# A change to a kernel

A Trainium2 kernel in Tile for eight cores. Each change is traced through the code before it is run; then its result is given, and at the end why.

## The inputs

From the reference program:

~~~python
kernel_name = 'mk_prb_d1_jaxref_r8_52eec8'
~~~

The reference program's inputs, by name, type and shape, before any split over the cores:

~~~text
L0_attn_x: bfloat16 [8, 1024, 128]
L0_attn_W_qkv: bfloat16 [128, 384]
L0_attn_W_o: bfloat16 [128, 128]
L0_ffn_centroids: bfloat16 [8, 128]
L0_ffn_ln_g: bfloat16 [8, 128]
L0_ffn_ln_b: bfloat16 [8, 128]
L0_ffn_w1: bfloat16 [8, 512, 128]
L0_ffn_b1: bfloat16 [8, 512]
L0_ffn_w2: bfloat16 [8, 128, 512]
L0_ffn_b2: bfloat16 [8, 128]
~~~

## The kernel

This version passes the check below.

~~~python
import numpy as np
import ml_dtypes
from contextlib import ExitStack
from concourse import mybir
import concourse.bass as bass
from concourse.libnrt import PhysicalAddress, get_dma_mask_from_physical, logical_to_physical_core_id
BF = mybir.dt.bfloat16
F16 = mybir.dt.float16
F32 = mybir.dt.float32
ALU = mybir.AluOpType
ACT = mybir.ActivationFunctionType
AX = mybir.AxisListType
ET = mybir.EngineType
ALLC = ("core_a", "core_b", "hbm")
EPS = 1e-5
CAP = 64
def input_shard_spec():
    return {
        "L0_attn_x": (ALLC, None, None),
        "L0_ffn_ln_g": (ALLC, None),
        "L0_ffn_ln_b": (ALLC, None),
        "L0_ffn_w1": (ALLC, None, None),
        "L0_ffn_b1": (ALLC, None),
        "L0_ffn_w2": (ALLC, None, None),
    }
def _consts():
    p = np.arange(128)
    tri = (p[:, None] < p[None, :]).astype(np.float64)
    cm = (np.arange(32)[None, :] >= (p % 32)[:, None]).astype(np.float64)
    gm = (((p // 8) % 4)[:, None] == (np.arange(32) // 8)[None, :]).astype(np.float64)
    hm = (((p // 8) % 4)[:, None] == np.arange(4)[None, :]).astype(np.float64)
    e64 = np.tile(64.0 * np.arange(8), 8)[None, :].repeat(128, 0)
    prio = np.tile(8.0 - np.arange(8), 8)[None, :].repeat(128, 0)
    return np.concatenate([tri, cm, gm, hm, e64, prio], 1).astype(ml_dtypes.bfloat16)
def kernel(tc, ins, outs):
    nc = tc.nc
    out = outs[0]
    V, S, G, T = nc.vector, nc.scalar, nc.gpsimd, nc.tensor
    c2_np = _consts()
    c2_d = nc.inline_tensor(c2_np, name="cst")
    groups = [list(range(8))]
    with ExitStack() as stack:
        sb = stack.enter_context(tc.sbuf_pool(name="sb", bufs=1))
        dp = stack.enter_context(tc.tile_pool(name="dp", bufs=1, space=bass.MemoryType.DRAM))
        psp = stack.enter_context(tc.psum_pool(name="psp", bufs=1))
        def pa(dt=F32, n=512):
            return psp.tile([128, n], dt, name="pa", tag="pa", bufs=5)
        def pf(dt=F32, n=512):
            return psp.tile([128, n], dt, name="pf", tag="pf", bufs=3)
        def sbt(shape, dt, name):
            return sb.tile(shape, dt, name=name)
        wl1 = sbt([128, 8, 512], BF, "wl1")
        wl2 = sbt([128, 8, 512], BF, "wl2")
        land = [sbt([128, 7, 2, 128], BF, f"land{k}") for k in range(4)]
        cc = stack.enter_context(tc.collective(
            replica_groups=groups, shared_outs=[wl1[:], wl2[:]] + [t[:] for t in land], sems=6))
        stack.enter_context(tc.manual_schedule(engines={ET.PE, ET.Activation, ET.DVE, ET.Pool}))
        x = sbt([128, 8, 128], BF, "x")
        xr = ins["L0_attn_x"][0].rearrange("(b p) d -> p b d", p=128)
        wq = sbt([128, 3, 128], BF, "wq")
        cent = sbt([8, 128], BF, "cent")
        w1 = sbt([128, 4, 128], BF, "w1")
        lg = sbt([128, 1], BF, "lg")
        lb = sbt([128, 1], BF, "lb")
        c2 = sbt([128, c2_np.shape[1]], BF, "c2")
        b1 = sbt([1, 512], BF, "b1")
        w2 = sbt([128, 512], BF, "w2")
        b2 = sbt([128, 4, 128], BF, "b2")
        xp = sbt([128, 4, 2, 128], BF, "xp")
        wo = sbt([128, 128], BF, "wo")
        S.preload_act_table_set("natural_log_exp_and_others")
        nc.sync.dma_start(out=x[:, 0:4, :], in_=xr[:, 0:4, :])
        nc.sync.dma_start(out=x[:, 4:8, :], in_=xr[:, 4:8, :])
        nc.sync.dma_start(out=wq[:], in_=ins["L0_attn_W_qkv"][:, :].rearrange("d (t n) -> d t n", t=3))
        nc.sync.dma_start(out=cent[:], in_=ins["L0_ffn_centroids"][:, :])
        nc.sync.dma_start(out=w1[:], in_=ins["L0_ffn_w1"][0].rearrange("(p c) d -> p c d", c=4))
        nc.sync.dma_start(out=lg[:], in_=ins["L0_ffn_ln_g"][:, :].rearrange("o d -> d o"))
        nc.sync.dma_start(out=lb[:], in_=ins["L0_ffn_ln_b"][:, :].rearrange("o d -> d o"))
        nc.sync.dma_start(out=c2[:], in_=c2_d[:, :])
        nc.sync.dma_start(out=b1[:], in_=ins["L0_ffn_b1"][:, :])
        nc.sync.dma_start(out=w2[:], in_=ins["L0_ffn_w2"][0])
        nc.sync.dma_start(out=wo[:], in_=ins["L0_attn_W_o"][:, :])
        b2r = ins["L0_ffn_b2"][:, :].rearrange("(q h) d -> h q d", h=2)
        for h in range(2):
            nc.sync.dma_start(out=b2[64 * h:64 * h + 64], in_=b2r[h:h + 1].broadcast_to([64, 4, 128]))
        nc.sync.dma_start(out=xp[:], in_=ins["L0_attn_x"][0].rearrange("(k p t) d -> p k t d", p=128, t=2))
        tri, cm, gm = c2[:, 0:128], c2[:, 128:160], c2[:, 160:192]
        e64, prio = c2[:, 196:260], c2[:, 260:324]
        ones = sbt([128, 128], BF, "ones")
        V.memset(ones[:], 1.0)
        ident = sbt([128, 128], BF, "ident")
        G.affine_select(out=ident[:], in_=ones[:], pattern=[[-1, 128]], compare_op=ALU.is_equal, fill=0.0, base=0, channel_multiplier=1)
        eps1 = sbt([128, 1], F32, "eps1")
        V.memset(eps1[:], EPS)
        A = sbt([128, 128], BF, "A")
        cen = sbt([128, 128], BF, "cen")
        V.tensor_scalar(cen[:], ident[:], -1.0 / 128, None, ALU.add)
        iot = sbt([128, 512], F16, "iot")
        G.iota(iot[:], pattern=[[1, 512]], base=0, channel_multiplier=0, allow_small_or_imprecise_dtypes=True)
        sidx = sbt([128, 4], F32, "sidx")
        G.iota(sidx[:], pattern=[[128, 4]], base=0, channel_multiplier=1, allow_small_or_imprecise_dtypes=True)
        vm = sbt([128, 3, 8, 128], BF, "vm")
        V.memset(vm[:, 0:2].rearrange("p j b n -> p (j b n)").bitcast(F32), 0.0)
        kx = sbt([128, 32, 4, 32], BF, "kx")
        vx = sbt([128, 32, 128], BF, "vx")
        G.memset(vx[:].rearrange("p c n -> p (c n)").bitcast(F32), 0.0)
        Sf = sbt([128, 32, 128], BF, "Sf")
        G.memset(Sf[:].rearrange("p c n -> p (c n)").bitcast(F32), 0.0)
        xT = sbt([128, 1024], BF, "xT")
        st = sbt([128, 8, 6], F32, "st")
        mv = sbt([128, 8, 2], F32, "mv")
        mu = mv[:, :, 0]
        var = mv[:, :, 1]
        wc = sbt([128, 3, 128], BF, "wc")
        wks = sbt([128, 16], F32, "wks")
        cT = sbt([128, 8], BF, "cT")
        w1t = sbt([128, 512], BF, "w1t")
        h_ps = pf()
        for _ in range(28):
            T.matmul(h_ps[:, 0:80], ones[:], ones[:, 0:80], start=True, stop=True)
        for h in range(2):
            xt_ps = pa(BF, 512)
            for b in range(4):
                T.transpose(xt_ps[:, 128 * b:128 * b + 128], x[:, 4 * h + b, :], ident[:])
            S.copy(xT[:, 512 * h:512 * h + 512], xt_ps[:])
        wk_ps = pf(F32, 128)
        T.matmul(wk_ps[:], cen[:], wq[:, 1, :], start=True, stop=True)
        ct_ps = pf(BF, 8)
        T.transpose(ct_ps[:], cent[:], ident[0:8, 0:8])
        wm_ps = pa(F32, 256)
        T.matmul(wm_ps[:], cen[:], wq[:, 0:3:2, :], start=True, stop=True)
        wt_ps = pf(BF, 1024)
        for c in range(4):
            T.transpose(wt_ps[:, 128 * c:128 * c + 128], w1[:, c, :], ident[:])
        wk3 = wk_ps[:].rearrange("p (h e) -> p h e", e=8)
        for b in range(6):
            V.bn_stats(st[:, b, :], x[:, b, :])
        V.tensor_reduce(wks[:], wk3, axis=AX.X, op=ALU.add)
        V.bn_stats(st[:, 6, :], x[:, 6, :])
        V.scalar_tensor_tensor(wc[:, 0, :].rearrange("p (h e) -> p h e", e=8),
                               wks[:].unsqueeze(2).broadcast_to([128, 16, 8]), -0.125, wk3, ALU.mult, ALU.add)
        V.bn_stats(st[:, 7, :], x[:, 7, :])
        for b in range(8):
            V.bn_aggr(mv[:, b, :], st[:, b, :])
        S.copy(cT[:], ct_ps[:])
        S.copy(wc[:, 1:3, :].rearrange("p t n -> p (t n)"), wm_ps[:])
        S.copy(w1t[:], wt_ps[:, 0:512])
        lnv = sbt([128, 8], F32, "lnv")
        sa = sbt([128, 8, 3], F32, "sa")
        nm1, r1p, r1 = sa[:, :, 0], sa[:, :, 1], sa[:, :, 2]
        al = sbt([128, 8], F32, "al")[:]
        r1sq = sbt([128, 8], F32, "r1sq")
        S.activation(lnv[:], var, ACT.Ln, bias=eps1[:])
        S.activation(r1sq[:], lnv[:], ACT.Exp, scale=-1.0)
        lgf = sbt([128, 1], F32, "lgf")
        G.tensor_copy(lgf[:], lg[:])
        G.tensor_scalar(A[:], ident[:], lgf[:], None, ALU.mult)
        G.tensor_scalar(A[0:1, :], ones[0:1, :], lgf[0:1, :], -1.0, ALU.mult, ALU.mult)
        G.tensor_copy(A[:, 0:1], lb[:])
        hm = sbt([128, 4], F32, "hm")
        G.tensor_copy(hm[:], c2[:, 192:196])
        qT = sbt([128, 1024], BF, "qT")
        v = sbt([128, 8, 128], BF, "v")
        kn = sbt([128, 8, 128], BF, "kn")
        ssq = sbt([128, 128], F32, "ssq")
        sq = sbt([128, 1024], BF, "sq")
        kk_ps = [pa() for _ in range(2)]
        af_ps = pf(F32, 72)
        def kmm(h):
            for b in range(4):
                T.matmul(kk_ps[h][:, 128 * b:128 * b + 128], xT[:, 512 * h + 128 * b:512 * h + 128 * b + 128], wc[:, 0, :], start=True, stop=True)
            S.square(sq[:, 512 * h:512 * h + 512], kk_ps[h][:])
        v_ps = []
        def vmm(h):
            v_ps.append(pa())
            for b in range(4):
                T.matmul(v_ps[h][:, 128 * b:128 * b + 128], xT[:, 512 * h + 128 * b:512 * h + 128 * b + 128], wc[:, 2, :], start=True, stop=True)
        T.matmul(af_ps[:, 64:72], ones[:], cT[:], start=True, stop=True)
        for b in range(8):
            T.matmul(af_ps[:, 8 * b:8 * b + 8], xT[:, 128 * b:128 * b + 128], cT[:], start=True, stop=True)
        kmm(0)
        S.activation(r1, lnv[:], ACT.Exp, scale=-0.5)
        kmm(1)
        vmm(0)
        def e3(t):
            return t.rearrange("p (b e) -> p b e", e=8)
        def be(t):
            return t.unsqueeze(2).broadcast_to([128, 8, 8])
        def h3(t):
            return t.rearrange("p (b h) -> p b h", h=16)
        def bh(t):
            return t.unsqueeze(2).broadcast_to([128, 8, 16])
        vv = sbt([128, 8], F32, "vv")
        r8 = sbt([128, 8], F32, "r8")
        aff = sbt([128, 64], F32, "aff")
        tmp = sbt([128, 64], F32, "tmp")
        mx = sbt([128, 8], F32, "mx")
        eq = sbt([128, 64], F32, "eq")
        m2 = sbt([128, 8], F32, "m2")
        oh = sbt([128, 64], BF, "oh")
        lim = sbt([128, 8], F32, "lim")
        lnv2 = sbt([128, 8], F32, "lnv2")
        r12 = sbt([128, 8], F32, "r12")
        nm2 = sbt([128, 8], F32, "nm2")
        xh = sbt([128, 8, 128], BF, "xh")
        def sumsq(i):
            V.tensor_reduce(ssq[:, 16 * i:16 * i + 16], sq[:, 128 * i:128 * i + 128].rearrange("p (h e) -> p h e", e=8), axis=AX.X, op=ALU.add)
        V.tensor_tensor(e3(tmp[:]), af_ps[:, 64:72].unsqueeze(1).broadcast_to([128, 8, 8]), be(mu), ALU.mult)
        V.tensor_tensor(vv[:], var, r1sq[:], ALU.mult)
        V.tensor_tensor(aff[:], af_ps[:, 0:64], tmp[:], ALU.subtract)
        V.tensor_scalar(r8[:], r1sq[:], 0.125, None, ALU.mult)
        V.tensor_reduce(mx[:], e3(aff[:]), axis=AX.X, op=ALU.max)
        sumsq(0)
        V.tensor_tensor(e3(eq[:]), e3(aff[:]), be(mx[:]), ALU.is_equal)
        sumsq(1)
        V.tensor_tensor(eq[:], eq[:], prio, ALU.mult)
        sumsq(2)
        S.activation(lnv2[:], vv[:], ACT.Ln, bias=eps1[:])
        V.tensor_tensor(lnv2[:], lnv2[:], lnv[:], ALU.add)
        V.tensor_reduce(m2[:], e3(eq[:]), axis=AX.X, op=ALU.max)
        V.tensor_tensor(al, mx[:], r1, ALU.mult)
        sumsq(3)
        V.tensor_tensor(e3(oh[:]), e3(eq[:]), be(m2[:]), ALU.is_equal)
        wf_ps = pf()
        T.matmul(wf_ps[:], A[:], w1t[:], start=True, stop=False)
        T.matmul(wf_ps[:], ident[0:1, :], b1[:].rearrange("o (p c) -> o c p", c=4), start=False, stop=True)
        q_ps = [pa() for _ in range(2)]
        def qmm(h):
            T.matmul(q_ps[h][:], wc[:, 1, :], xT[:, 512 * h:512 * h + 512], start=True, stop=True)
        qmm(0)
        cum_ps = pf(F32, 64)
        oh4 = oh[:].rearrange("p (g t e) -> p g t e", t=2, e=8)
        cum4 = cum_ps[:].rearrange("p (g t e) -> p g t e", t=2, e=8)
        T.matmul(cum4[:, :, 0, :], tri, oh4[:, :, 0, :], start=True, stop=False)
        T.matmul(cum4[:, :, 0, :], ones[0:1, :], e64[0:1, 0:32].rearrange("o (g e) -> o g e", e=8), start=False, stop=True)
        T.matmul(cum4[:, :, 1, :], tri, oh4[:, :, 1, :], start=True, stop=False)
        T.matmul(cum4[:, :, 1, :], ones[0:1, :], e64[0:1, 0:32].rearrange("o (g e) -> o g e", e=8), start=False, stop=False)
        T.matmul(cum4[:, :, 1, :], ones[:], oh4[:, :, 0, :], start=False, stop=True)
        sp = sbt([128, 2, 4, 3], F32, "sp")
        alp = sbt([128, 2, 4, 1], F32, "alp")
        xp2 = sbt([128, 4, 2, 128], F32, "xp2")
        def pair(src, dst, n, name):
            bounce = dp.tile([128, 8 * n], F32, name=name)
            nc.sync.dma_start(out=bounce[:], in_=src)
            br = bounce[:].rearrange("(q t) (k h s) -> h q t k s", t=2, h=2, s=n)
            def read():
                for h in range(2):
                    for t in range(2):
                        nc.sync.dma_start(out=dst[64 * h:64 * h + 64, t], in_=br[h, :, t])
            return read
        def xres(k, t, eng=S):
            sc, sh = sp[:, t, k, 1:2], sp[:, t, k, 0:1]
            if eng is S:
                S.activation(xp2[:, k, t, :], xp[:, k, t, :], ACT.Identity, bias=sh, scale=sc)
            else:
                eng.tensor_scalar(xp2[:, k, t, :], xp[:, k, t, :], sc, sh, ALU.mult, ALU.add)
        G.tensor_tensor(nm1, mu, r1, ALU.mult)
        G.tensor_scalar(r1p, r1, 1.0, None, ALU.add)
        G.tensor_scalar(nm1, nm1, -1.0, None, ALU.mult)
        G.memset(vm[:, 2].rearrange("p b n -> p (b n)").bitcast(F32), 0.0)
        sp_read = pair(sa[:].rearrange("p b s -> p (b s)"), sp, 3, "sbounce")
        sumsq(4)
        V.tensor_tensor(tmp[:], oh[:], e64, ALU.mult)
        sumsq(5)
        V.tensor_reduce(lim[:], e3(tmp[:]), axis=AX.X, op=ALU.add)
        S.copy(v[:, 0:4, :].rearrange("p b d -> p (b d)"), v_ps[0][:])
        S.activation(r12[:], lnv2[:], ACT.Exp, scale=-0.5)
        sumsq(6)
        V.tensor_scalar(lim[:], lim[:], CAP - 0.5, None, ALU.add)
        sumsq(7)
        V.scalar_tensor_tensor(nm2[:], mu, -1.0, r12[:], ALU.mult, ALU.mult)
        wp1 = sbt([128, 512], BF, "wp1")
        S.copy(wp1[:], wf_ps[:])
        cc.remote_dma_broadcast_einops(wl1[:], wp1[:], remote_sem=cc.sems[0], repeat="R p f -> S p R f")
        cc.wait_inc(cc.sems[0], 16, acquire=[wl1[:]])
        for b in range(4):
            G.tensor_scalar(xh[:, b, :], x[:, b, :], r12[:, b:b + 1], nm2[:, b:b + 1], ALU.mult, ALU.add)
        G.memset(xh[:, 0:4, 0:1], 1.0)
        S.copy(qT[:, 0:512], q_ps[0][:])
        vmm(1)
        S.copy(v[:, 4:8, :].rearrange("p b d -> p (b d)"), v_ps[1][:])
        for j in range(3):
            nc.sync.dma_start(out=vm[0:32 * j + 32, j, :, :], in_=v[0:32 * j + 32, :, :])
        qmm(1)
        w2t_ps = pf(BF, 1024)
        for c in range(4):
            T.transpose(w2t_ps[:, 128 * c:128 * c + 128], w2[:, c:512:4], ident[:])
        h_ps = pf()
        for _ in range(3):
            T.matmul(h_ps[:], xT[:, 0:128], xT[:, 0:512], start=True, stop=True)
        pos = sbt([128, 8], F32, "pos")
        posh = sbt([128, 8], F16, "posh")
        ovf = sbt([128, 8], BF, "ovf")
        P = sbt([128, 8, 512], BF, "P")
        def knorm(h):
            V.tensor_tensor(
                kn[:, 4 * h:4 * h + 4, :].rearrange("p b (h e) -> p (b h) e", e=8),
                kk_ps[h][:].rearrange("p (h e) -> p h e", e=8),
                ssq[:, 64 * h:64 * h + 64].unsqueeze(2).broadcast_to([128, 64, 8]), ALU.mult)
        def onehot(b, eng=V):
            eng.tensor_scalar(P[:, b, :], iot[:], pos[:, b:b + 1], None, ALU.is_equal)
        V.tensor_tensor(tmp[:], cum_ps[:], oh[:], ALU.mult)
        V.tensor_tensor(h3(ssq[:]), h3(ssq[:]), bh(r8[:]), ALU.mult)
        S.activation(ssq[:], ssq[:], ACT.Ln, bias=eps1[:])
        S.activation(ssq[:], ssq[:], ACT.Exp, scale=-0.5)
        S.activation(al, al, ACT.Exp, scale=-1.0)
        V.tensor_reduce(pos[:], e3(tmp[:]), axis=AX.X, op=ALU.add)
        V.tensor_tensor(ovf[:], pos[:], lim[:], ALU.is_ge)
        V.scalar_tensor_tensor(pos[:], ovf[:], 4096.0, pos[:], ALU.mult, ALU.add)
        for b in range(4):
            onehot(b)
        V.tensor_copy(posh[:], pos[:])
        prow = dp.tile([1, 1024], F16, name="prow")
        pb = sbt([128, 1024], F16, "pb")
        nc.sync.dma_start(out=prow[0].rearrange("(b p) -> p b", p=128), in_=posh[:])
        sp_read()
        nc.sync.dma_start(out=pb[:], in_=prow[:].broadcast_to([128, 1024]))
        V.tensor_tensor(h3(ssq[:]), h3(ssq[:]), bh(r1sq[:]), ALU.mult)
        knorm(0)
        knorm(1)
        V.tensor_scalar(al, al, 1.0, None, ALU.add)
        V.reciprocal(al, al)
        wp2 = sbt([128, 512], BF, "wp2")
        S.copy(wp2[:], w2t_ps[:, 0:512])
        for b in range(4, 8):
            G.tensor_scalar(xh[:, b, :], x[:, b, :], r12[:, b:b + 1], nm2[:, b:b + 1], ALU.mult, ALU.add)
        G.memset(xh[:, 4:8, 0:1], 1.0)
        cc.remote_dma_broadcast_einops(wl2[:], wp2[:], remote_sem=cc.sems[1], repeat="R p f -> S p R f")
        cc.wait_inc(cc.sems[1], 16, acquire=[wl2[:]])
        def vexp(i):
            for h in range(4):
                for j in range(4):
                    G.tensor_copy(
                        vx[32 * h:32 * h + 32].rearrange("s (b j) (g h d) -> s j b g h d", j=4, g=4, h=4)[:, j, 4 * i:4 * i + 4, :, h, :],
                        v[32 * j:32 * j + 32, 4 * i:4 * i + 4, :].rearrange("s b (g h d) -> s b g h d", g=4, h=4)[:, :, :, h, :])
        vexp(0)
        cnt = sbt([1, 8], F32, "cnt")
        flag = sbt([1, 1], F32, "flag")
        I32 = mybir.dt.int32
        over = [None]
        def count():
            n_ps = pf(F32, 8)
            T.matmul(n_ps[0:1, :], ones[:, 0:1], ovf[:], start=True, stop=True)
            S.activation(cnt[:], n_ps[0:1, :], ACT.Copy, accum_out=flag[:])
        def load():
            over[0] = nc.values_load(flag[:].bitcast(I32), engines=[ET.PE, ET.Activation, ET.DVE],
                                     skip_runtime_bounds_check_because="only compared with zero")
        PT = sbt([128, 4, 1024], BF, "PT")
        def ptr(h, eng=V):
            for q in range(4):
                eng.tensor_scalar(PT[:, q, 512 * h:512 * h + 512], pb[:, 512 * h:512 * h + 512], sidx[:, q:q + 1], None, ALU.is_equal)
        kT = sbt([128, 1024], BF, "kT")
        def kexp(i):
            for h in range(4):
                V.tensor_scalar(kx[:, 16 * i:16 * i + 16, h, :], kT[:, 512 * i:512 * i + 512].rearrange("p (c s) -> p c s", s=32), hm[:, h:h + 1], None, ALU.mult)
        def ktr(i):
            kt_ps = pa(BF, 512)
            for b in range(4):
                T.transpose(kt_ps[:, 128 * b:128 * b + 128], kn[:, 4 * i + b, :], ident[:])
            S.copy(kT[:, 512 * i:512 * i + 512], kt_ps[:])
        S.copy(qT[:, 512:1024], q_ps[1][:])
        xs = sbt([128, 8, 4, 64], BF, "xs")
        def dispatch(g):
            xs_ps = pf()
            for t in range(2):
                T.matmul(xs_ps[:], xh[:, 2 * g + t, :], P[:, 2 * g + t, :], start=(t == 0), stop=(t == 1))
            S.copy(xs[:, :, g, :], xs_ps[:].rearrange("p (e s) -> p e s", s=64))
        hT = sbt([128, 2, 8, 4, 128], BF, "hT")
        ys = sbt([128, 2, 2, 4, 128], BF, "ys")
        def up(i, e, eng, warm=0):
            h_ps = pf()
            for _ in range(warm):
                T.matmul(h_ps[:], xT[:, 0:128], xT[:, 0:512], start=True, stop=True)
            for f in range(4):
                T.matmul(h_ps[:, 128 * f:128 * f + 128], wl1[:, e, 128 * f:128 * f + 128],
                         xs[:, e, 2 * i:2 * i + 2, :].rearrange("p g s -> p (g s)"), start=True, stop=True)
            dst = hT[:, i, e, :, :].rearrange("p f s -> p (f s)")
            if eng is S:
                S.activation(dst, h_ps[:], ACT.Relu)
            else:
                V.tensor_scalar(dst, h_ps[:], 0.0, None, ALU.max)
        def down(i, g, mid=None, parts=1):
            n = 4 // parts
            y_ps = [pf(F32, 128 * n) for _ in range(parts)]
            for q in range(4):
                if mid and q == n:
                    mid()
                for f in range(4):
                    for t in range(2):
                        e = 2 * q + t
                        T.matmul(y_ps[q // n][64 * t:64 * t + 64, 128 * (q % n):128 * (q % n) + 128], hT[:, i, e, f, 64 * g:64 * g + 64],
                                 wl2[:, e, 128 * f:128 * f + 128], start=(q % n == 0 and f == 0), stop=(f == 3),
                                 tile_position=(0, 64 * t), skip_group_check=True)
            def fin(p=0):
                q = slice(n * p, n * p + n)
                V.tensor_tensor(ys[:, i, g, q, :], y_ps[p][:].rearrange("p (q d) -> p q d", q=n), b2[:, q, :], ALU.add)
            return fin
        b2w = sbt([1, 8, 128], BF, "b2w")
        nc.sync.dma_start(out=b2w[:], in_=ins["L0_ffn_b2"][:, :].unsqueeze(0))
        mk = sbt([128, 8, 8], F32, "mk")
        mp = sbt([128, 2, 4, 8], F32, "mp")
        xo = sbt([128, 256], BF, "xo")
        ho = sbt([128, 4, 256], BF, "ho")
        identf = sbt([128, 128], F32, "identf")
        def overflow():
            V.tensor_copy(identf[:], ident[:])
            V.tensor_tensor(mk[:], oh[:].rearrange("p (b e) -> p b e", e=8), be(ovf[:]), ALU.mult)
            V.tensor_tensor(mk[:], mk[:], be(al), ALU.mult)
            m_ps = pf(F32, 64)
            for t in range(2):
                for h in range(2):
                    T.matmul(m_ps[64 * h:64 * h + 64, 32 * t:32 * t + 32], identf[:, t::2], mk[:, h::2, :],
                             start=True, stop=True, tile_position=(0, 64 * h))
            V.tensor_copy(mp[:].rearrange("p t k e -> p (t k e)"), m_ps[:])
            for k in range(4):
                xo_ps = pf(BF, 256)
                for t in range(2):
                    T.transpose(xo_ps[:, 128 * t:128 * t + 128], xh[:, 2 * k + t, :], ident[:])
                S.copy(xo[:], xo_ps[:])
                for e in range(8):
                    for i in range(2):
                        o_ps = pf()
                        for f in range(2):
                            c = 256 * i + 128 * f
                            T.matmul(o_ps[:, 256 * f:256 * f + 256], wl1[:, e, c:c + 128], xo[:], start=True, stop=True)
                        S.activation(ho[:, 2 * i:2 * i + 2, :].rearrange("p f s -> p (f s)"), o_ps[:], ACT.Relu)
                    o_ps = pf(F32, 256)
                    for t in range(2):
                        T.matmul(o_ps[:, 128 * t:128 * t + 128], ones[0:1, :], b2w[0:1, e, :], start=True, stop=False)
                        for f in range(4):
                            T.matmul(o_ps[:, 128 * t:128 * t + 128], ho[:, f, t::2], wl2[:, e, 128 * f:128 * f + 128],
                                     start=False, stop=(f == 3))
                    for t in range(2):
                        base = (res if k < 2 else xp2)[:, k, t, :]
                        V.scalar_tensor_tensor(base, o_ps[:, 128 * t:128 * t + 128], mp[:, t, k, e:e + 1], base, ALU.mult, ALU.add)
        sc = sbt([128, 4, 32, 32], BF, "sc")
        sraw = sbt([128, 4, 512], BF, "sraw")
        cm3 = cm.unsqueeze(1).broadcast_to([128, 16, 32])
        def scores(h):
            s_ps = [pa() for _ in range(4)]
            for c in range(16):
                cx = 16 * h + c
                for g in range(4):
                    pr = slice(32 * g, 32 * g + 32)
                    T.matmul(s_ps[g][:, 32 * c:32 * c + 32], kx[pr, cx, :, :].rearrange("p h s -> p (h s)"),
                             qT[pr, 32 * cx:32 * cx + 32], start=True, stop=True, tile_position=(32 * g, 0))
            return s_ps
        def mask_dve(h, g, t):
            V.tensor_tensor(sc[:, g, 16 * h:16 * h + 16, :], t[g][:].rearrange("p (c t) -> p c t", t=32), cm3, ALU.mult)
        def mask_pool(h, g, t):
            S.copy(sraw[:, 2 * h + g, :], t[g][:])
            G.tensor_tensor(sc[:, g, 16 * h:16 * h + 16, :], sraw[:, 2 * h + g, :].rearrange("p (c t) -> p c t", t=32), cm3, ALU.mult)
        yT = sbt([128, 1024], BF, "yT")
        def sfill(h, g, eng):
            pr = slice(32 * g, 32 * g + 32)
            c = slice(16 * h, 16 * h + 16)
            (S.copy if eng is S else nc.sync.dma_start if eng is None else eng.tensor_copy)(Sf[pr, c, 32 * g:32 * g + 32], Sc[pr, c, :])
        def inter(h):
            y_ps = pa()
            for b in range(4):
                for j in range(4):
                    c, n = 4 * b + j, 128 if j == 0 else 32
                    cx = 16 * h + c
                    T.matmul(y_ps[:, 32 * c:32 * c + n], Sf[:, cx, :], qT[:, 32 * cx:32 * cx + n],
                             start=(c == 0), stop=False, skip_group_check=True)
            return y_ps
        def intra(h, y_ps):
            for c in range(16):
                cx = 16 * h + c
                for g in range(4):
                    T.matmul(y_ps[32 * g:32 * g + 32, 32 * c:32 * c + 32], vx[:, cx, 32 * g:32 * g + 32],
                             sc[:, g, cx, :], start=False, stop=True, tile_position=(0, 32 * g), skip_group_check=True)
            S.copy(yT[:, 512 * h:512 * h + 512], y_ps[:])
        res = sbt([128, 4, 2, 128], F32, "res")
        ot = sbt([128, 4, 2, 128], BF, "ot")
        def wout(h):
            a_ps = pa()
            for g in range(2):
                for t in range(2):
                    o = 256 * g + 128 * t
                    c = slice(512 * h + 256 * g + t, 512 * h + 256 * g + 256, 2)
                    T.matmul(a_ps[:, o:o + 128], yT[:, c], wo[:], start=True, stop=True)
            def fin(g):
                for t in range(2):
                    o, k = 256 * g + 128 * t, 2 * h + g
                    V.scalar_tensor_tensor(res[:, k, t, :], a_ps[:, o:o + 128], sp[:, t, k, 2:3], xp2[:, k, t, :], ALU.mult, ALU.add)
            return fin
        def comb(i, g):
            c_ps = pa(F32, 256)
            k = 2 * i + g
            for q in range(4):
                for t in range(2):
                    T.matmul(c_ps[:, 128 * t:128 * t + 128], PT[:, q, 256 * k + t:256 * k + 256:2], ys[:, i, g, q, :],
                             start=(q == 0 and t == 0), stop=(q == 3), skip_group_check=True)
            def fin():
                for t in range(2):
                    V.scalar_tensor_tensor(ot[:, k, t, :], c_ps[:, 128 * t:128 * t + 128], alp[:, t, k], res[:, k, t, :], ALU.mult, ALU.add)
            return fin
        dispatch(0)
        dispatch(1)
        ktr(0)
        count()
        up(0, 0, S)
        up(0, 1, S)
        up(0, 2, S)
        g_ps = [pa() for _ in range(2)]
        for h in range(2):
            gv = g_ps[h][:].rearrange("p (b j n) -> p b j n", j=4, n=32)
            for b in range(4 * h, 4 * h + 4):
                for g in range(4):
                    T.matmul(gv[32 * g:32 * g + 32, b - 4 * h, 1:4, :], kn[:, b, 32 * g:32 * g + 32],
                             vm[:, :, b, 32 * g:32 * g + 32], start=(b == 4 * h), stop=True,
                             tile_position=(0, 32 * g), skip_group_check=True)
            for b in range(4 * h + 3):
                lo = max(b + 1 - 4 * h, 0)
                for g in range(4):
                    T.matmul(gv[32 * g:32 * g + 32, lo:4, 0, :], kn[:, b, 32 * g:32 * g + 32],
                             v[:, b:b + 1, 32 * g:32 * g + 32].broadcast_to([128, 4 - lo, 32]), start=False, stop=True,
                             tile_position=(0, 32 * g), skip_group_check=True)
        kexp(0)
        ktr(1)
        up(0, 3, S, 1)
        Sc = sbt([128, 32, 32], BF, "Sc")
        V.memset(Sc[:, 0, :], 0.0)
        V.tensor_tensor(Sc[:, 1:16, :], g_ps[0][:, 32:512].rearrange("p (c n) -> p c n", n=32),
                        gm.unsqueeze(1).broadcast_to([128, 15, 32]), ALU.mult)
        V.tensor_tensor(Sc[:, 16:32, :], g_ps[1][:].rearrange("p (c n) -> p c n", n=32),
                        gm.unsqueeze(1).broadcast_to([128, 16, 32]), ALU.mult)
        for b in range(4, 8):
            onehot(b)
        t0 = scores(0)
        mask_pool(0, 0, t0)
        mask_pool(0, 1, t0)
        up(0, 4, S)
        up(0, 5, V)
        mask_dve(0, 2, t0)
        mask_dve(0, 3, t0)
        load()
        dispatch(2)
        dispatch(3)
        for g in range(4):
            sfill(0, g, V)
        up(0, 6, S)
        kexp(1)
        up(0, 7, V)
        up(1, 0, S)
        y0 = inter(0)
        xres(0, 0)
        xres(0, 1)
        xres(1, 0)
        xres(1, 1)
        intra(0, y0)
        vexp(1)
        up(1, 1, S)
        f = down(0, 0)
        for g in range(4):
            sfill(1, g, None)
        pair(al, alp, 1, "abounce")()
        ptr(0)
        w0 = wout(0)
        f()
        up(1, 2, S)
        up(1, 3, S)
        t1 = scores(1)
        mask_pool(1, 0, t1)
        mask_pool(1, 1, t1)
        w0(0)
        w0(1)
        f = down(0, 1)
        mask_dve(1, 2, t1)
        for t in range(2):
            xres(2, t)
        mask_dve(1, 3, t1)
        f()
        def rest():
            up(1, 4, S)
            ca = comb(0, 0)
            ca()
            y1 = inter(1)
            up(1, 5, S)
            cb = comb(0, 1)
            cb()
            up(1, 6, S)
            up(1, 7, S)
            ptr(1)
            intra(1, y1)
            for t in range(2):
                xres(3, t)
            f2 = down(1, 0)
            f2()
            w1 = wout(1)
            w1(0)
            w1(1)
            c2 = []
            f3 = down(1, 1, mid=lambda: c2.append(comb(1, 0)), parts=2)
            f3(0)
            c2[0]()
            f3(1)
            cb = comb(1, 1)
            cb()
        with tc.If(over[0] == 0, preferred_fallthrough_block=True) as cmp:
            rest()
        with cmp.Else():
            overflow()
            rest()
        outr = out.rearrange("r (k p t) d -> k p r t d", p=128, t=2)
        for arm in tc.SwitchCoreId([ET.Pool, ET.SP], n=256):
            rank = arm.logical % 8
            phys = [logical_to_physical_core_id(arm.logical - rank + r, arm.node_id_4, trn_type="TRN2") for r in range(8)]
            if rank:
                dst = PhysicalAddress.from_phys(phys[0], node_id=arm.node_id_4)
                mask = get_dma_mask_from_physical(arm.pa.phys, phys[0])
                for k in range(4):
                    cc.remote_dma(land[k][:, rank - 1], ot[:, k], remote_sem=cc.sems[2 + k],
                                  pid=dst.pnc, routing_id=dst.rid, dma_engine_mask=mask)
            else:
                inc = sum(bin(get_dma_mask_from_physical(p, phys[0])).count("1") for p in phys[1:])
                for k in range(4):
                    nc.sync.dma_start(out=outr[k, :, 0], in_=ot[:, k])
                    cc.wait_inc(cc.sems[2 + k], inc, acquire=[land[k][:]])
                    nc.sync.dma_start(out=outr[k, :, 1:8], in_=land[k][:])
~~~

## The check

Each version is built for the chip and then run in the instruction-level simulator with its race detector on. The run must end, and the outputs must be finite and agree with the reference within bounds. A version can fail by a data race, a semaphore race, a deadlock, NaN or inf, wrong values, a read of memory that it has not written, or a refusal by the build. The simulator fills memory that was never written with NaN and refuses most reads of bytes that still belong to an earlier tile. Tile gives a tile its slot at its first write; tiles of one tag take their slots in the order in which the code first writes them, while other ready work may be reordered; a deadlock over slots is found when the kernel is built. The race detector takes semaphore waits and drains, with what follows from them, as order. Queue order serves between TensorE's matmuls and transposes, except in the row-tile case below; on another engine it does not order a compute instruction's write after an earlier compute instruction's read, whatever the distance. It also counts as data races, when nothing orders them, two engines on one PSUM bank and 32-partition quadrant, reads included; two matmuls from different row tiles of one tiling mode into one bank and quadrant; and two Pool instructions in which different Q7 cores both read or both write the same 16 partitions, the cores being counted from each operand's start partition. A wait on an engine's compute instruction covers its earlier compute instructions. Most reads of SBUF or PSUM bytes last written under another tensor's name are refused, padding included.

## Change 1, to the kernel above

~~~diff
--- before.py
+++ after.py
@@ -27,8 +27,8 @@
     p = np.arange(128)
     tri = (p[:, None] < p[None, :]).astype(np.float64)
     cm = (np.arange(32)[None, :] >= (p % 32)[:, None]).astype(np.float64)
-    gm = (((p // 8) % 4)[:, None] == (np.arange(32) // 8)[None, :]).astype(np.float64)
-    hm = (((p // 8) % 4)[:, None] == np.arange(4)[None, :]).astype(np.float64)
+    gm = ((p % 4)[:, None] == (np.arange(32) // 8)[None, :]).astype(np.float64)
+    hm = ((p % 4)[:, None] == np.arange(4)[None, :]).astype(np.float64)
     e64 = np.tile(64.0 * np.arange(8), 8)[None, :].repeat(128, 0)
     prio = np.tile(8.0 - np.arange(8), 8)[None, :].repeat(128, 0)
     return np.concatenate([tri, cm, gm, hm, e64, prio], 1).astype(ml_dtypes.bfloat16)
@@ -133,17 +133,20 @@
         for c in range(4):
             T.transpose(wt_ps[:, 128 * c:128 * c + 128], w1[:, c, :], ident[:])
         wk3 = wk_ps[:].rearrange("p (h e) -> p h e", e=8)
+        def ghe(t):
+            return t.rearrange("p (g e h) -> p g h e", g=4, h=4)
         for b in range(6):
             V.bn_stats(st[:, b, :], x[:, b, :])
         V.tensor_reduce(wks[:], wk3, axis=AX.X, op=ALU.add)
         V.bn_stats(st[:, 6, :], x[:, 6, :])
-        V.scalar_tensor_tensor(wc[:, 0, :].rearrange("p (h e) -> p h e", e=8),
-                               wks[:].unsqueeze(2).broadcast_to([128, 16, 8]), -0.125, wk3, ALU.mult, ALU.add)
+        V.scalar_tensor_tensor(ghe(wc[:, 0, :]), wks[:].rearrange("p (g h) -> p g h", h=4).unsqueeze(3).broadcast_to([128, 4, 4, 8]),
+                               -0.125, wk_ps[:].rearrange("p (g h e) -> p g h e", g=4, h=4), ALU.mult, ALU.add)
         V.bn_stats(st[:, 7, :], x[:, 7, :])
         for b in range(8):
             V.bn_aggr(mv[:, b, :], st[:, b, :])
         S.copy(cT[:], ct_ps[:])
-        S.copy(wc[:, 1:3, :].rearrange("p t n -> p (t n)"), wm_ps[:])
+        S.copy(ghe(wc[:, 1, :]), wm_ps[:, 0:128].rearrange("p (g h e) -> p g h e", g=4, h=4))
+        S.copy(wc[:, 2, :], wm_ps[:, 128:256])
         S.copy(w1t[:], wt_ps[:, 0:512])
         lnv = sbt([128, 8], F32, "lnv")
         sa = sbt([128, 8, 3], F32, "sa")
@@ -204,7 +207,7 @@
         nm2 = sbt([128, 8], F32, "nm2")
         xh = sbt([128, 8, 128], BF, "xh")
         def sumsq(i):
-            V.tensor_reduce(ssq[:, 16 * i:16 * i + 16], sq[:, 128 * i:128 * i + 128].rearrange("p (h e) -> p h e", e=8), axis=AX.X, op=ALU.add)
+            V.tensor_reduce(ssq[:, 16 * i:16 * i + 16].rearrange("p (g h) -> p g h", h=4), ghe(sq[:, 128 * i:128 * i + 128]), axis=AX.X, op=ALU.add)
         V.tensor_tensor(e3(tmp[:]), af_ps[:, 64:72].unsqueeze(1).broadcast_to([128, 8, 8]), be(mu), ALU.mult)
         V.tensor_tensor(vv[:], var, r1sq[:], ALU.mult)
         V.tensor_tensor(aff[:], af_ps[:, 0:64], tmp[:], ALU.subtract)
@@ -258,6 +261,7 @@
         G.tensor_scalar(r1p, r1, 1.0, None, ALU.add)
         G.tensor_scalar(nm1, nm1, -1.0, None, ALU.mult)
         G.memset(vm[:, 2].rearrange("p b n -> p (b n)").bitcast(F32), 0.0)
+        G.memset(kx[:, 16:32].rearrange("p c h s -> p (c h s)").bitcast(F32), 0.0)
         sp_read = pair(sa[:].rearrange("p b s -> p (b s)"), sp, 3, "sbounce")
         sumsq(4)
         V.tensor_tensor(tmp[:], oh[:], e64, ALU.mult)
@@ -294,9 +298,9 @@
         P = sbt([128, 8, 512], BF, "P")
         def knorm(h):
             V.tensor_tensor(
-                kn[:, 4 * h:4 * h + 4, :].rearrange("p b (h e) -> p (b h) e", e=8),
-                kk_ps[h][:].rearrange("p (h e) -> p h e", e=8),
-                ssq[:, 64 * h:64 * h + 64].unsqueeze(2).broadcast_to([128, 64, 8]), ALU.mult)
+                kn[:, 4 * h:4 * h + 4, :].rearrange("p b (g e h) -> p (b g) e h", g=4, h=4),
+                kk_ps[h][:].rearrange("p (x e h) -> p x e h", e=8, h=4),
+                ssq[:, 64 * h:64 * h + 64].rearrange("p (x h) -> p x h", h=4).unsqueeze(2).broadcast_to([128, 16, 8, 4]), ALU.mult)
         def onehot(b, eng=V):
             eng.tensor_scalar(P[:, b, :], iot[:], pos[:, b:b + 1], None, ALU.is_equal)
         V.tensor_tensor(tmp[:], cum_ps[:], oh[:], ALU.mult)
@@ -351,6 +355,10 @@
                 eng.tensor_scalar(PT[:, q, 512 * h:512 * h + 512], pb[:, 512 * h:512 * h + 512], sidx[:, q:q + 1], None, ALU.is_equal)
         kT = sbt([128, 1024], BF, "kT")
         def kexp(i):
+            if i:
+                for h in range(4):
+                    nc.sync.dma_start(out=kx[h::4, 16:32, h, :], in_=kT[h::4, 512:1024].rearrange("p (c s) -> p c s", s=32))
+                return
             for h in range(4):
                 V.tensor_scalar(kx[:, 16 * i:16 * i + 16, h, :], kT[:, 512 * i:512 * i + 512].rearrange("p (c s) -> p c s", s=32), hm[:, h:h + 1], None, ALU.mult)
         def ktr(i):
@@ -517,31 +525,33 @@
                     T.matmul(gv[32 * g:32 * g + 32, lo:4, 0, :], kn[:, b, 32 * g:32 * g + 32],
                              v[:, b:b + 1, 32 * g:32 * g + 32].broadcast_to([128, 4 - lo, 32]), start=False, stop=True,
                              tile_position=(0, 32 * g), skip_group_check=True)
+        onehot(4)
+        onehot(5)
         kexp(0)
         ktr(1)
-        up(0, 3, S, 1)
         Sc = sbt([128, 32, 32], BF, "Sc")
         V.memset(Sc[:, 0, :], 0.0)
         V.tensor_tensor(Sc[:, 1:16, :], g_ps[0][:, 32:512].rearrange("p (c n) -> p c n", n=32),
                         gm.unsqueeze(1).broadcast_to([128, 15, 32]), ALU.mult)
         V.tensor_tensor(Sc[:, 16:32, :], g_ps[1][:].rearrange("p (c n) -> p c n", n=32),
                         gm.unsqueeze(1).broadcast_to([128, 16, 32]), ALU.mult)
-        for b in range(4, 8):
-            onehot(b)
+        up(0, 3, V, 1)
+        onehot(6)
+        onehot(7)
+        kexp(1)
         t0 = scores(0)
         mask_pool(0, 0, t0)
         mask_pool(0, 1, t0)
         up(0, 4, S)
-        up(0, 5, V)
         mask_dve(0, 2, t0)
         mask_dve(0, 3, t0)
+        up(0, 5, V)
         load()
         dispatch(2)
         dispatch(3)
         for g in range(4):
             sfill(0, g, V)
         up(0, 6, S)
-        kexp(1)
         up(0, 7, V)
         up(1, 0, S)
         y0 = inter(0)
~~~

### Trace

1. Hunks in order.
   - `gm` and `hm` now test `p % 4` in place of `(p // 8) % 4`.
   - Helper `ghe` is new. The K weight `wc[:, 0]` is written through it, and the `wm_ps` copy is split into a permuted Q part and a plain V part.
   - `sumsq` reduces through `ghe`.
   - Pool gets a memset of `kx[:, 16:32]`.
   - `knorm` uses `(x e h)` views.
   - `kexp(1)` becomes four DMAs on SP with partition step 4.
   - `onehot(4..7)`, `up(0, 3)`, `up(0, 5)` and `kexp(1)` move, and `up(0, 3)` is now evacuated by V. PSUM tags `pa` and `pf` are touched by the moves.

2. Column layout of K and Q. `wk_ps` column is 32g+8h+e. `ghe` views the target as `(g e h)` and permutes to g, h, e, so element (g,h,e) lands at 32g+4e+h. For g=1, h=2, e=3, source 51 goes to target 46. The mean term `wks` has 16 values viewed as `(g h)`, then `unsqueeze(3)` and a broadcast to [128,4,4,8], so each head keeps its own sum. Q takes `wm_ps[:, 0:128]`. The product was formed from `wq[:, 0:3:2, :]`, so columns 0..127 are Q and 128..255 are V. K and Q therefore share one permutation, and V stays in (g h d).

3. Are these operands legal? Each has the partition dim plus three free dims, in a scalar_tensor_tensor, a tensor_reduce, a tensor_tensor and an ACT copy. The Trainium skill's VectorE scalar-operand page describes the two-tensor layout as three 3-D patterns, and the SBUF page says the partition count is carried separately, so three free dims fit. Only `wk_ps` is a PSUM input in the STT, and only `kk_ps` in `knorm`. Outputs are in SBUF, and all operands start at partition 0.

4. Norms. `sumsq(i)` reads 128 columns as g,h,e with e innermost at stride 4 and writes `ssq[16i+4g+h]`. For i=0 the slice is 0..15, for i=3 it is 48..63, and for i=7 it is 112..127. `bh(r8)` and `bh(r1sq)` multiply per 16-wide block, so they do not depend on head order. In `knorm(1)`, `ssq[:, 64:128]` becomes (x=16, h=4) with x=4b+g, broadcast over e. `kk_ps` is x,e,h with 512/32=16. The output merges b (step 128) with g (step 32), and 4·32=128 makes that merge exact. Value at x=5, e=2, h=3 is scaled by `ssq[64+23]`, which is b=1, g=1, h=3. Correct.

5. Masks against the layout. State: `g_ps` rows come from `kn[:, b, 32g:32g+32]`, thus row 4e+h inside group g, and columns are (h d) from V. The mask must keep row%4 == column//8, which is the new `gm`. `Sf` then contracts rows (g e h) with `qT` rows in the same order, and outputs (g h d) for `wo` as before. Scores: `kx` row p must survive in slot h only when p%4==h, which is the new `hm`. Score output rows are (h s), so `cm` with `p % 32` remains right. `vx` is keyed by h and s, independent of e.

6. Does `kexp(1)` fill the same values? For h=0 the destination partitions are 0,4,…,124; for h=3 they are 3,7,…,127; 32 in each case. The destination shape is [32,16,32], and the source `kT[h::4, 512:1024]` viewed `(c s)` is [32,16,32]. The remaining three slots of each row need zeros. The memset covers `kx[:, 16:32]`, 16·4·32=2048 bf16 or 1024 fp32 words, contiguous per partition, at byte offset 4096. So every byte `scores(1)` reads for cx 16..31 is written under the name `kx`.

7. Is a partition step of 4 legal on a DMA? The one-row rule of the SBUF page is stated for compute engines. The DMA page warns of later dims that step partitions, and says the partition comes from dim 0. Here the stepping dim is dim 0, while c and s remain inside the row. The Trainium skill does not say outright that a stepped dim 0 works, and no other printed DMA steps SBUF partitions. This keeps some doubt, but nothing printed refuses it. Both sides are bf16, so there is no cast on the SP queue. The count is 32·16 runs per DMA, about 32 per engine, far below 65,535.

8. Ordering of those DMAs. The writer of `kT[:, 512:1024]` is the ACT copy in `ktr(1)`, traced before `kexp(1)`, so RAW is tracked. The Pool memset and the DMA overlap in bytes, so WAW is tracked. `scores(1)` reads after both in the trace. `kT` is not rewritten, and `kexp(0)` touches only c 0..15. The four DMAs write disjoint partitions. Runs of 64 bytes are below 512, where the DMA page speaks of read-modify-write; the neighbouring slots in a row were zeroed by the awaited memset and get no other writer.

9. Pool neighbours. The new memset stands after the memset of `vm[:, 2]` and before the `xh` tensor_scalars. All start at partition 0 over 128 partitions, so core k serves its own 16 in each. `vexp`, which shifts partitions, touches `vx` and `v`, not `kx`. No cross-core pair on one buffer is added; on the same 16 partitions the memset's write and `vexp`'s shifted writes are such a pair, whatever the buffer, and Tile likely orders them.

10. Could the moves deadlock over `pf` (3 slots)? The order stays up(0,0..5), dispatch(2), dispatch(3), up(0,6). `up(0, 3)` takes the slot freed by the ACT Relu of up(0,0). Its V max stands after the two `Sc` products, which need only `g_ps`. PE runs `g_ps`, ktr(1), up(0,3), scores(0), so V's wait is met. `up(0, 5)` on V now follows `mask_dve(0, 2)` and `(0, 3)`, which need scores(0), earlier on PE. dispatch(2) needs V's up(0,3) and dispatch(3) needs ACT's up(0,4). up(0,6) needs V's up(0,5), whose inputs all precede it on PE. Closed.

11. And `pa` (5 slots)? The order is kt0, g0, g1, kt1, s0..s3. The scores need slots of g0 and g1 at most, freed by the `Sc` products, which precede any V instruction waiting on the scores. ktr(1) needs a slot from the earlier q, v or `kk_ps` tiles, freed by ACT copies or by V's `knorm`. Tiles in different slots are different banks, so no new collision pair appears.

12. Moved reads. `onehot(4)` and `(5)` before `kexp(0)` need only `pos` and `iot`, both long written; `P[:, 4:8]` is read by dispatch(2) and (3), traced after all four. `load()` still follows `count()`. On SP the new DMAs wait on ACT and Pool work traced earlier and precede `sfill(1, g, None)`, so no cycle through SP is seen.

13. Weighing. The permutation is consistent through K, Q, norms, state, scores and both masks, and no fault was found. The riskiest new access is the stepped-partition DMA into `kx[h::4, 16:32, h, :]`; its bytes are closed by `G.memset(kx[:, 16:32]...)` for the zeros and by the trace order of `ktr(1)`. Remaining doubt: the builder refusing the stepped slice, or some unseen operand limit. The forecast is a pass.

Verdict before the run: it passes the check (chance of passing: 85 in 100).

### Result

The version was refused by the build.

~~~text
AssertionError: scalar_tensor_tensor: out lowers to [[384, 128], [32, 4], [1, 4], [4, 8]], which has 3 free dimensions of more than one element; the compiler back end takes at most two besides the partition dimension (contiguous dimensions merge: slice or rearrange the operand so that they do, or issue one scalar_tensor_tensor per outer index) (the compiler back end: "ScalarTensorTensor instruction requires 2D or 3D inputs")
~~~

## Trying a fix

The message names the output of the `scalar_tensor_tensor` on V. `ghe(wc[:, 0, :])` gives g, h, e with counts 4, 4, 8 and steps 32, 1, 4. The 384 is the row of `wc` (3·128) and 128 its partitions. Neither pair of neighbours merges: h covers 4·1, not the 32 of g, and e has step 4 where a merge under h would need h to step 32. Three free dimensions remain against a limit of two. The change set this off by putting the permuted view in this instruction; step 3 wrongly accepted it. A repair that keeps the `scalar_tensor_tensor` has to keep target 32g+4e+h and each head's own sum, with one dimension fewer. Issuing one instruction per g leaves h and e. The other permuted operands belong to `tensor_reduce`, `tensor_tensor` and ACT copies, which this message does not limit.

~~~diff
--- before.py
+++ after.py
@@ -140,6 +140,8 @@
         V.tensor_reduce(wks[:], wk3, axis=AX.X, op=ALU.add)
         V.bn_stats(st[:, 6, :], x[:, 6, :])
-        V.scalar_tensor_tensor(ghe(wc[:, 0, :]), wks[:].rearrange("p (g h) -> p g h", h=4).unsqueeze(3).broadcast_to([128, 4, 4, 8]),
-                               -0.125, wk_ps[:].rearrange("p (g h e) -> p g h e", g=4, h=4), ALU.mult, ALU.add)
+        for g in range(4):
+            V.scalar_tensor_tensor(wc[:, 0, 32 * g:32 * g + 32].rearrange("p (e h) -> p h e", h=4),
+                                   wks[:, 4 * g:4 * g + 4].unsqueeze(2).broadcast_to([128, 4, 8]), -0.125,
+                                   wk3[:, 4 * g:4 * g + 4, :], ALU.mult, ALU.add)
         V.bn_stats(st[:, 7, :], x[:, 7, :])
         for b in range(8):
~~~

Each output now has free dimensions [1, 4], [4, 8]; the broadcast sums have two and the PSUM slice is contiguous. The four writes are disjoint and fill all 128 K columns with the same values. No tile or slot is added. The refusal may have hidden others: `knorm` and the Q copy still have an operand with three free dimensions, though the two-tensor layout names 3-D patterns, and the DMAs step partitions by 4. A pass is likelier than not. Chance of passing: 77 in 100.

The patched version passed the check.

The run confirms the split by g and, since the patched version keeps them, the three-dimensional operands of `knorm`, `sumsq` and the Q copy, and the partition-step DMAs of `kexp(1)`; it was not run on a chip. The patch cures the fault. It gives up the single instruction for K, now four, and keeps the whole permutation. The code shows no other place to mend.

## Why change 1 failed

The rule that decides comes from the message: `scalar_tensor_tensor` takes at most two free dimensions besides the partition dimension, counted after merging. Before the change, the `"p (h e) -> p h e"` views had at most two, of 16 and 8, which kept the same instruction legal.

The limit is not one for all instructions. The `tensor_tensor` in `knorm` has a broadcast operand of steps 4, 0, 1, the `tensor_reduce` in `sumsq` reads three free dimensions, and the ACT copy of Q writes three; all of them were built and passed.

On a chip. The build refuses this version, so no program exists and nothing reaches a chip.

The trace in hindsight. Step 3 went wrong: "The Trainium skill's VectorE scalar-operand page describes the two-tensor layout as three 3-D patterns, and the SBUF page says the partition count is carried separately, so three free dims fit." That layout, `s3s3d3_tt`, is given there as one without immediates, while this instruction carries -0.125. One conclusion was stretched over four different instructions without a separate count for each. The exact limit of two comes from the message, but the change raised `scalar_tensor_tensor` from two free dimensions to three, with nothing cited to allow it for an instruction with an immediate; that called for open doubt.

Step 13 placed the remaining doubt chiefly on the stepped-partition DMA of step 7, with "some unseen operand limit" only as an afterthought. The patched version leaves those DMAs unchanged, so they build and pass the simulator. Step 2's arithmetic holds: source 51 goes to 32+12+2=46.

To carry over. When a change permutes the columns of a `scalar_tensor_tensor` operand, count the free dimensions left after merging for that instruction by itself, since it takes at most two besides the partition dimension. A limit that fits `tensor_tensor` does not carry over to it.
